# A change to a kernel

A Trainium2 kernel in raw Bass. Each change is traced through the code before it is run; then its result is given, and at the end why.

## The inputs

The reference program's inputs, by name, type and shape:

~~~text
L0_attn_x: float32 [4, 2048, 512]
L0_attn_W_kv_down: float32 [512, 128]
L0_attn_W_k_up: float32 [128, 512]
L0_attn_W_v_up: float32 [128, 512]
L0_attn_W_q: float32 [512, 512]
L0_attn_W_q_rope: float32 [512, 32]
L0_attn_W_k_rope: float32 [128, 32]
L0_attn_W_o: float32 [512, 512]
L0_ffn_W_r: float32 [512, 512]
L0_ffn_W_k: float32 [512, 512]
L0_ffn_W_v: float32 [512, 512]
L0_ffn_mu_r: float32 [512]
L0_ffn_mu_k: float32 [512]
L0_c: float32 [4, 512]
L0_wmod: float32 [512, 3072]
~~~

## The kernel

This version passes the check below. Parts that the changes do not touch are left out, as marked.

~~~python
from contextlib import ExitStack
import concourse.bass as bass
from concourse import mybir
F32 = mybir.dt.float32
F32R = mybir.dt.float32r
BF16 = mybir.dt.bfloat16
ALU = mybir.AluOpType
ACT = mybir.ActivationFunctionType
AX_X = mybir.AxisListType.X
P = 128
NB, T, D = 4, 2048, 512
NH, HD, DR = 16, 32, 32
DC = 128
CH = 512
NCH = NB * T // CH
TCH = T // CH
NC = D // P
TB = CH // P
GH = P // HD
NG = NH // GH
NU = NG * NB
SCALE = (HD + DR) ** -0.5
# ... lines 23 to 26 left out
def waits(eng, *pairs):
    pairs = [(sem, v if isinstance(v, int) else eng.snap(v)) for sem, v in pairs]
    for sem, v in pairs:
        eng.wait_ge(sem, v)
def wait_alone(eng, sem, value, mark):
    eng.wait_ge(sem, value)
    eng.sem_inc(mark, 1)
# ... lines 34 to 37 left out
def setup(nc, keep, dram, scratch, prj):
    with ExitStack() as ctx:
        sb = lambda n, s, d: ctx.enter_context(nc.sbuf_tensor("mod_" + n, s, d))
        sem = lambda n: ctx.enter_context(nc.semaphore("mod_" + n))
# ... lines 42 to 56 left out
        def _(sp):
# ... lines 58 to 64 left out
            sp.dma_start(scratch["gate"], gate[:]).then_inc(gate_stored, 16)
            sp.wait_ge(gate_stored, 16)
        @block.scalar
        def _(act):
# ... lines 69 to 71 left out
            for raw, (hi, lo) in prj["weights"]:
                act.copy(hi[:], raw[:]).then_inc(w_hi, 1)
# ... lines 74 to 88 left out
        def _(dve):
# ... lines 90 to 101 left out
            link(dve.reciprocal(e_t[:], e_t[:]))
            dve.tensor_tensor(s_t[:], c_t[:], e_t[:], ALU.mult).then_inc(s_ready, 1)
# ... lines 104 to 107 left out
            for i, plus in enumerate((0.0, 1.0, 0.0, 1.0)):
                for b in range(NB):
                    dve.tensor_scalar(keep["mod"][:, i, :, b * TCH:(b + 1) * TCH],
                                      ps_col[:, i, :, b:b + 1].broadcast_to([P, NC, TCH]), plus, None, ALU.add)
# ... lines 112 to 114 left out
            link(dve.scalar_tensor_tensor(out=gabs[:], in0=graw[:], scalar=-1.0, in1=graw[:], op0=ALU.mult, op1=ALU.max))
            link(dve.tensor_scalar(graw[:], graw[:], 0.0, 2.0, ALU.is_ge, ALU.mult))
            link(dve.tensor_scalar(graw[:], graw[:], -1.0, None, ALU.add))
            dve.scalar_tensor_tensor(out=gate[:], in0=gabs[:], scalar=0.25, in1=graw[:],
                                     op0=ALU.max, op1=ALU.mult).then_inc(gate_ready, 1)
# ... lines 120 to 156 left out
def projection_buffers(nc, ctx):
    sb = lambda n, s, d: ctx.enter_context(nc.sbuf_tensor("prj_" + n, s, d))
# ... lines 159 to 166 left out
def projection(nc, keep, dram, scratch, prj):
    with ExitStack() as ctx:
        sb = lambda n, s, d: ctx.enter_context(nc.sbuf_tensor("prj_" + n, s, d))
        sem = lambda n: ctx.enter_context(nc.semaphore("prj_" + n))
# ... lines 171 to 181 left out
        q, k = pair("q", [P, NG, CH]), pair("k", [P, NG, CH])
        v_sb = sb("v_sb", [P, NG, TB, P], F32)
# ... lines 184 to 208 left out
        sp_mark, dve_mark = sem("sp_mark"), sem("dve_mark")
        block = ctx.enter_context(nc.Block())
        @block.sync
        def _(sp):
# ... lines 213 to 215 left out
            to = {a: scratch[a].rearrange("(g n) p t -> n p g t", g=NG) for a in ("q_hi", "q_lo", "k_hi", "k_lo")}
            to_v = scratch["v"].rearrange("(g n) p m c -> n p g m c", g=NG)
            to_r = [[scratch[a].rearrange("(g n) p t -> n p g t", g=NG) for a in pr]
                    for pr in (("qr_hi", "kr_hi"), ("qr_lo", "kr_lo"))]
            def body(n, load_x, load_tab):
                if load_x:
                    wait_alone(sp, xn_ready, TB * (n + 1) + TB, sp_mark)
                    sp.dma_start(x_sb[:], x_v[n + 2]).then_inc(x_in, 16)
                wait_alone(sp, hi_ready, len(HI) * n + HI["q3"], sp_mark)
                sp.dma_start(to["q_hi"][n], as_f32(q[0][:])).then_inc(st_q, 16)
                wait_alone(sp, *was_taken("q3", n), sp_mark)
                wait_alone(sp, *was_taken("q2", n), sp_mark)
                wait_alone(sp, *was_taken("q1", n), sp_mark)
                wait_alone(sp, *was_taken("q0", n), sp_mark)
                sp.dma_start(to["q_lo"][n], as_f32(q[1][:])).then_inc(st_q, 16)
                wait_alone(sp, rot_hi, 2 * n + 2, sp_mark)
                if load_tab:
                    sp.dma_start(rot_tab[:], dram["rope"][n + 1]).then_inc(tab_in, 16)
                for j in range(2):
                    sp.dma_start(to_r[0][j][n], as_f32(rot[0][:, j, None, :]).broadcast_to([DR, NG, CH])).then_inc(st_r, 16)
                wait_alone(sp, rot_lo, 2 * n + 2, sp_mark)
                for j in range(2):
                    sp.dma_start(to_r[1][j][n], as_f32(rot[1][:, j, None, :]).broadcast_to([DR, NG, CH])).then_inc(st_r, 16)
                wait_alone(sp, hi_ready, len(HI) * n + HI["k3"], sp_mark)
                sp.dma_start(to["k_hi"][n], as_f32(k[0][:])).then_inc(st_k, 16)
                for g in ("k3", "k2", "k1", "k0"):
                    wait_alone(sp, *was_taken(g, n), sp_mark)
                sp.dma_start(to["k_lo"][n], as_f32(k[1][:])).then_inc(st_k, 16)
                for g in ("v0", "v1", "v2", "v3"):
                    wait_alone(sp, *was_taken(g, n), sp_mark)
# ... lines 246 to 253 left out
        def _(dve):
            for t in taken:
                dve.sem_inc(t, 1)
# ... lines 257 to 265 left out
            def normalise(n, reuse):
                dve.wait_ge(rstd_done, n + 1)
                if reuse:
                    dve.wait_ge(t_ready, NC * n)
                for m in range(TB):
                    dve.tensor_scalar(xn[:, m, :], x_sb[:, m, :], mv[:, m, 0:1], rstd[:, m:m + 1],
                                      ALU.subtract, ALU.mult).then_inc(xn_ready, 1)
            def modulate(n, reuse):
                for c in range(NC):
# ... lines 275 to 277 left out
                    dve.tensor_scalar(h_f[:, c, :], ps_t[:, c, :], keep["mod"][:, 1, c, bass.ds(n, 1)],
                                      keep["mod"][:, 0, c, bass.ds(n, 1)], ALU.mult, ALU.add).then_inc(hf_ready, 1)
            def rotate(g, j, n, reuse):
# ... lines 281 to 284 left out
                dve.tensor_tensor(rot_a[:, j, :], ps[0:DR, b, :], rot_tab[0:DR, :], ALU.mult).then_inc(rot_mul, 1)
                dve.tensor_tensor(rot_b[:, j, :], ps[DR:2 * DR, b, :], rot_tab[DR:2 * DR, :], ALU.mult).then_inc(taken[b], 1)
# ... lines 287 to 297 left out
            def body(n, nxt, reuse):
# ... lines 299 to 306 left out
                if nxt:
                    normalise(n + 1, True)
# ... lines 309 to 318 left out
            normalise(0, False)
# ... lines 320 to 325 left out
        def _(act):
            for s in (st_q, st_k, st_v, st_r):
                act.sem_inc(s, 1)
            def split_h(n, c, reuse):
# ... lines 330 to 332 left out
                act.copy(h[0][:, c, :], h_f[:, c, :]).then_inc(hhi_ready, 1)
            def high_part(g, dst, n, store, per):
# ... lines 335 to 337 left out
                act.copy(dst, ps[:, IDX[g] % 4, :]).then_inc(hi_ready, 1)
            def take_v(m, n):
# ... lines 340 to 342 left out
                act.copy(v_sb[:, :, m, :], ps[:, b, :].rearrange("p (g c) -> p g c", g=NG)).then_inc(taken[b], 1)
            def rotary_high(j, n):
                act.wait_ge(rot_sum, 2 * n + j + 1)
                act.wait_ge(st_r, 64 * n + 1)
                act.copy(rot[0][:, j, :], rot_f[:, j, :]).then_inc(rot_hi, 1)
# ... lines 348 to 441 left out
STEPS = [TB * (j + 1) for j in range(TCH)]
FIRST = [sum(STEPS[:j]) for j in range(TCH)]
NSTEP = sum(STEPS)
# ... lines 445 to 458 left out
def max_pieces(j):
    return [(j, hh, r, kc) for kc in range(j + 1) for hh in range(GH) for r in range(TB)]
def for_next(item):
    return item[0] < 2 or (item[0] == 2 and item[-1] == 0)
def room(s):
    if s == NSTEP:
        return CH // 2
    return step_width(s) * (2 if any(s - FIRST[j] in (2, 3) for j in range(1, TCH)) else 5) // 5
def max_schedule():
    plan = {s: [] for s in range(NSTEP + 1)}
# ... lines 469 to 471 left out
    for items, steps in ((own, range(1, 22)), (ahead, range(23, NSTEP + 1))):
# ... lines 473 to 478 left out
    for j in range(TCH):
        last = max(s for s in plan if pieces[j][-1] in plan[s])
        plan[min(last + 1, NSTEP)].append((j, "turn"))
    return plan
def attention(nc, keep, scratch):
    with ExitStack() as ctx:
        sb = lambda n, s, d: ctx.enter_context(nc.sbuf_tensor("att_" + n, s, d))
        sem = lambda n: ctx.enter_context(nc.semaphore("att_" + n))
        k_a = sb("k_a", [P, GH, T], F32R)
        k_b = sb("k_b", [2 * HD + 1, GH, T], F32R)
        q_a = [sb(f"q_a{j}", [P, GH, CH], F32R) for j in range(TCH)]
        q_b = [sb(f"q_b{j}", [2 * HD + 1, GH, CH], F32R) for j in range(TCH)]
        v = sb("v", [P, TCH, TB, P], F32)
        probs = [sb(f"probs{i}", [P, GH, CH], F32) for i in range(RING)]
        k_next = sb("k_next", [P, GH, CH], F32R)
        sum_g = sb("sum_g", [P, GH, CH], F32)
# ... lines 495 to 501 stand in the diff
        ps_m = ctx.enter_context(nc.psum_tensor("att_ps_m", [P, MBANKS, CH], F32))
        q_in = [sem(f"q_in{j}") for j in range(TCH)]
        k_in = [sem(f"k_in{j}") for j in range(TCH)]
        v_in = [sem(f"v_in{j}") for j in range(TCH)]
        m_in = [sem(f"m_in{j}") for j in range(TCH)]
        scores_ready = sem("scores_ready")
        probs_ready = sem("probs_ready")
        pv_done = sem("pv_done")
# ... lines 510 to 519 stand in the diff
        cleared = sem("cleared")
        PLAN = max_schedule()
        ORDER = [item for s in range(NSTEP + 1) for item in PLAN[s]]
        AHEAD = (max_pieces(0) + [(0, "turn")] + max_pieces(1) + [it for it in max_pieces(2) if for_next(it)]
                 + [(1, "turn")])
        NPIECE = len(ORDER)
        assert NSTEP % RING == 0
        NAHEAD = len(AHEAD)
        SHARES = sum_shares()
        def heads_ready(u, s, hh):
            return GH * (NSTEP * u + s) + hh + 1 + SBANKS
        def future_cleared(u, j, i):
            return TB * (TCH * u + j) + i - TB * j + 1
        def summed(u, j, i):
            return len(SHARES) * (u + 1) + next(n for n, (jj, steps) in enumerate(SHARES) if jj == j and i in steps) + 1
        CLOSED = [j for j in range(TCH) if set(SHARE_OF[j]) != {"T"}]
        def denominators_ready(u, j):
            if j not in CLOSED:
                return pv_done, NSTEP * u + FIRST[j] + STEPS[j] + RING
            return den_ready, len(CLOSED) * u + CLOSED.index(j) + 2
        DEN_AT = {min(FIRST[j] + STEPS[j] + 1, NSTEP): j for j in range(TCH)}
# ... lines 541 to 547 left out
        sp_mark, pool_mark = sem("sp_mark"), sem("pool_mark")
        block = ctx.enter_context(nc.Block())
        @block.sync
        def _(sp):
            heads = {a: scratch[a].rearrange("n (h r) t -> n r h t", h=GH) for a in ("q_hi", "q_lo", "k_hi", "k_lo")}
            def rotary(a, i):
                return scratch[a][i][:, None, :].broadcast_to([DR, GH, CH])
            def load_q(u, j):
                i = TCH * u + j
                for row, src in ((0, heads["q_hi"][i]), (HD, rotary("qr_hi", i)),
                                 (2 * HD, heads["q_hi"][i]), (3 * HD, rotary("qr_hi", i))):
                    sp.dma_start(as_f32(q_a[j][row:row + HD, :, :]), src).then_inc(q_in[j], 16)
                for row, src in ((0, heads["q_lo"][i]), (HD, rotary("qr_lo", i))):
                    sp.dma_start(as_f32(q_b[j][row:row + HD, :, :]), src).then_inc(q_in[j], 16)
            def load_k(u, j):
                i = TCH * u + j
                for row, src in ((0, heads["k_hi"][i]), (HD, rotary("kr_hi", i)),
                                 (2 * HD, heads["k_lo"][i]), (3 * HD, rotary("kr_lo", i))):
                    sp.dma_start(as_f32(k_a[row:row + HD, :, j * CH:(j + 1) * CH]), src).then_inc(k_in[j], 16)
                for row, src in ((0, heads["k_hi"][i]), (HD, rotary("kr_hi", i))):
                    sp.dma_start(as_f32(k_b[row:row + HD, :, j * CH:(j + 1) * CH]), src).then_inc(k_in[j], 16)
            def load_k_next(u):
                i = TCH * u
                for row, src in ((0, heads["k_hi"][i]), (HD, rotary("kr_hi", i)),
                                 (2 * HD, heads["k_lo"][i]), (3 * HD, rotary("kr_lo", i))):
                    sp.dma_start(as_f32(k_next[row:row + HD, :, :]), src).then_inc(kn_in, 16)
            def load_v(u, j):
                sp.dma_start(v[:, j, :, :], scratch["v"][TCH * u + j]).then_inc(v_in[j], 16)
            def place_max(u, j):
                wait_alone(sp, piece_taken, turned(u, j), sp_mark)
# ... lines 578 to 585 stand in the diff
                for j in range(TCH - 1):
                    if j >= 1:
                        place_max(u, j + 1)
                    if nxt:
                        wait_alone(sp, scores_ready, GH * (NSTEP * u + FIRST[j] + STEPS[j]), sp_mark)
                        load_q(u + 1, j)
                    store_o(u, j)
                if nxt:
                    for j in range(TCH):
                        wait_alone(sp, scores_ready, GH * (NSTEP * u + FIRST[TCH - 1] + TB * (j + 1)), sp_mark)
                        load_k(u + 1, j)
                        wait_alone(sp, pv_done, NSTEP * u + FIRST[TCH - 1] + TB * (j + 1) + RING, sp_mark)
                        load_v(u + 1, j)
                        if j == 1:
                            place_max(u + 1, 0)
                    load_q(u + 1, TCH - 1)
                store_o(u, TCH - 1)
                if nxt:
                    place_max(u + 1, 1)
            load_k_next(0)
            for j in range(TCH):
                load_q(0, j)
                load_k(0, j)
                load_v(0, j)
            place_max(0, 0)
            place_max(0, 1)
# ... lines 612 to 618 stand in the diff
            act.sem_inc(o_copied, 1)
            def exponentials(u, j, i):
                s = FIRST[j] + i
                c0 = max(0, i - TB * j) * P
                old = (s - RING) % NSTEP
                for hh in range(GH):
                    act.wait_ge(scores_ready, GH * (NSTEP * u + s) + hh + 1)
                    if hh == 0:
                        need = [(pv_done, NSTEP * u + s + 1)]
                        if SHARE_OF[STEP_OF[old][0]][STEP_OF[old][1]] != "T":
                            need.append((sum_added, summed(u if s >= RING else u - 1, *STEP_OF[old])))
                        waits(act, *need)
                    act.activation(probs[s % RING][:, hh, c0:CH], ps_s[(GH * s + hh) % SBANKS][:, c0:CH], ACT.Exp,
# ... lines 632 to 639 stand in the diff
                        exponentials(u, j, i)
                        if i == 0 and j:
                            take_output(u, j - 1)
                take_output(u, TCH - 1)
            with act.Fori(0, NU) as u:
# ... lines 645 to 653 stand in the diff
                    dve.wait_ge(piece_ready, seq + 1)
                    if item[1] == "turn":
                        dve.tensor_scalar(neg_max[:, j, :], ps_m[0:GH * TB, bank, 0:P], -1.0, None,
                                          ALU.mult).then_inc(piece_taken, 1)
                        continue
                    _, hh, r, kc = item
                    width = CH if kc < j else (r + 1) * P
                    dve.tensor_reduce(piece_max[:, j, hh * TB + r, kc:kc + 1], ps_m[:, bank, 0:width], AX_X,
                                      ALU.max).then_inc(piece_taken, 1)
# ... lines 663 to 682 stand in the diff
                        part = items[len(items) * n // (len(extra) + 1):len(items) * (n + 1) // (len(extra) + 1)]
                        if s == NSTEP:
                            part = items if n == 0 else []
                        maxima(u, part, place)
                        place += len(part)
                        if n < len(extra):
                            extra[n]()
            maxima(0, AHEAD, 0)
            with dve.Fori(0, NU - 1) as u:
                body(u, True)
            body(NU - 1, False)
        @block.gpsimd
        def _(pool):
            pool.sem_inc(sum_added, len(SHARES))
            pool.sem_inc(den_ready, 1)
            pool.memset(as_f32(k_b[2 * HD:2 * HD + 1, :, :]), 1.0).then_inc(ones_ready, 1)
            shares = {(j, steps[-1]): steps for j, steps in SHARES}
            def clear_future(u, j, i):
                at = probs[(FIRST[j] + i) % RING][:, :, (i - TB * j) * P:(i - TB * j + 1) * P]
                pool.affine_select(out=at, in_=at, compare_op=ALU.is_ge, fill=0.0, base=0, pattern=[[0, GH], [1, P]],
                                   channel_multiplier=-1).then_inc(cleared, 1)
            def body(u):
                for j in range(TCH):
                    for i in range(STEPS[j]):
# ... lines 707 to 710 left out
                        if i < TB * j and steps:
                            pool.wait_ge(probs_ready, heads_ready(u, s, GH - 1))
                        if i >= TB * j:
                            wait_alone(pool, probs_ready, heads_ready(u, s, GH - 1), pool_mark)
# ... lines 715 to 723 left out
            with pool.Fori(0, NU) as u:
                body(u)
        @block.tensor
        def _(pe):
            mm = pe.matmul
            pe.sem_inc(pv_done, RING)
            def loads(u):
                return 6 * 16 * (u + 1)
            def maximum(unit, item, place, u):
# ... lines 733 to 738 left out
                if item[1] == "turn":
                    pe.wait_ge(max_ready, TCH * u + j + 1)
                    pe.transpose(ps_m[0:GH * TB, bank, 0:P], row_max[:, j, :], keep["ident_f"][:]).then_inc(piece_ready, 1)
# ... lines 742 to 756 left out
            def scores(u, j, i, hh):
                s = FIRST[j] + i
                at, bank = GH * s + hh, (GH * s + hh) % SBANKS
                c0 = max(0, i - TB * j) * P
                used = at - SBANKS if at >= SBANKS else max(k for k in range(GH * NSTEP) if k % SBANKS == bank) - GH * NSTEP
                need = [(probs_ready, GH * NSTEP * u + used + 1 + SBANKS)]
                if i == 0 and hh == 0:
                    need.append((m_in[j], 16 * u + 16))
                if i == TB * j and hh == 0:
                    need.append((k_in[j], loads(u)))
                waits(pe, *need)
# ... lines 768 to 771 left out
            def over_keys(out, stat, mov, start, stop, c0=0):
                for hh in range(GH):
                    last = mm(out[hh * HD:(hh + 1) * HD, c0:CH], stat(hh), mov[:, hh, c0:CH],
                              start=start, stop=stop, skip_group_check=True)
                return last
            ones = lambda hh: keep["ones32"][:]
            def weighted_values(u, j, i):
                s = FIRST[j] + i
                c0 = max(0, i - TB * j) * P
                if i >= TB * j:
                    pe.wait_ge(cleared, future_cleared(u, j, i))
                else:
                    pe.wait_ge(probs_ready, heads_ready(u, s, GH - 1))
                if i == 0:
                    pe.wait_ge(o_copied, TCH * u + j + 1)
                if i == TB * j:
                    pe.wait_ge(v_in[j], 16 * u + 16)
                last = over_keys(ps_o, lambda hh: v[:, i // TB, i % TB, hh * HD:(hh + 1) * HD], probs[s % RING],
                                 start=(i == 0), stop=(i == STEPS[j] - 1), c0=c0)
# ... lines 791 to 803 stand in the diff
            def body(u, nxt):
                place = NAHEAD
                before = None
                for s in range(NSTEP + 1):
                    j, i = STEP_OF[s] if s < NSTEP else (TCH, 0)
                    parts = [lambda hh=hh: scores(u, j, i, hh) for hh in range(GH) if s < NSTEP]
                    if before:
                        parts.append(lambda: weighted_values(u, *before))
                    items = kept_items(s, nxt)
                    if s == NSTEP:
                        parts = [lambda: None] * (len(items) - 1) + parts
                    for n, part in enumerate(parts):
                        part()
                        for it in items[len(items) * n // len(parts):len(items) * (n + 1) // len(parts)]:
                            maximum(u, it, place, u + 1 if for_next(it) else u)
                            place += 1
                    if DEN_AT.get(s) in CLOSED:
                        close_denominators(u, DEN_AT[s])
                    before = (j, i)
            for place, item in enumerate(AHEAD):
                maximum(0, item, place, 0)
            pe.wait_ge(ones_ready, 1)
            with pe.Fori(0, NU - 1) as u:
                body(u, True)
            body(NU - 1, False)
def feedforward(nc, keep, dram, scratch, out):
    with ExitStack() as ctx:
        sb = lambda n, s, d: ctx.enter_context(nc.sbuf_tensor("ffn_" + n, s, d))
        sem = lambda n: ctx.enter_context(nc.semaphore("ffn_" + n))
        pair = lambda n, s: (sb(n + "_hi", s, F32R), sb(n + "_lo", s, F32R))
        w_o, w_r, w_k, w_v = (pair(n, [P, NC, D]) for n in ("w_o", "w_r", "w_k", "w_v"))
# ... lines 835 to 840 stand in the diff
        x1_kept = sb("x1_kept", [P, TB, D], F32)
        stats = sb("stats", [P, TB, 6], F32)
        mv = sb("mv", [P, TB, 2], F32)
        veps = sb("veps", [P, TB], F32)
        rstd = sb("rstd", [P, TB], F32)
        h2 = sb("h2", [P, NC, 1 + CH], F32)
        diff = sb("diff", [P, NC, CH], F32)
        mix_f = sb("mix_f", [P, 2, 2, CH], F32)
        mix_r, mix_k = pair("mix_r", [P, NC, CH]), pair("mix_k", [P, NC, CH])
        gate_r = sb("gate_r", [P, TB, D], F32)
        relu = sb("relu", [P, 2, CH], F32)
        act_f = sb("act_f", [P, 2, CH], F32)
# ... lines 853 to 864 stand in the diff
        bn_done, mv_done, veps_done, rstd_done = sem("bn_done"), sem("mv_done"), sem("veps_done"), sem("rstd_done")
        xn_ready, t_ready, h2_ready, carry_ready = sem("xn_ready"), sem("t_ready"), sem("h2_ready"), sem("carry_ready")
        diff_ready = sem("diff_ready")
        mix_ready, mix_hi, mix_lo = ([sem(f"{a}_{g}") for g in "rk"] for a in ("mix_ready", "mix_hi", "mix_lo"))
        gate_ready, actf_ready, act_hi, act_lo = (sem(n) for n in ("gate_ready", "actf_ready", "act_hi", "act_lo"))
        y_ready = sem("y_ready")
        GRP = [f"{a}{i}" for a in "rokv" for i in range(4)]
        IDX = {g: i for i, g in enumerate(GRP)}
        def skipped(g, n):
            return 1 if isinstance(n, int) and n == NCH - 1 and g[0] in "kv" else 0
        def ready(g, n):
            return grp_ready, 16 * n + IDX[g] + 5 - 4 * skipped(g, n)
        def bank_free(g, n):
            return taken[IDX[g] % 4], 4 * n + IDX[g] // 4 + 1 - skipped(g, n)
        def was_taken(g, n):
            return taken[IDX[g] % 4], 4 * n + IDX[g] // 4 + 2 - skipped(g, n)
        def o_ready(m, n):
            return (grp_ready, m + 1) if isinstance(n, int) and n == 0 else ready(f"o{m}", n - 1)
        def o_taken(m, n):
            return (taken[m], 1) if isinstance(n, int) and n == 0 else was_taken(f"o{m}", n - 1)
        dve_mark, pool_mark, sp_mark = sem("dve_mark"), sem("pool_mark"), sem("sp_mark")
        block = ctx.enter_context(nc.Block())
        @block.sync
        def _(sp):
# ... lines 889 to 898 stand in the diff
            sp.dma_start(x_sb[:], x_v[0]).then_inc(x_in, 16)
            sp.dma_start(gate[:], scratch["gate"][None].broadcast_to([P, NB, 2, D])).then_inc(gate_in, 16)
# ... lines 901 to 916 stand in the diff
                body(n, True)
            body(NCH - 2, False)
            body(NCH - 1, False)
            sp.wait_ge(y_stored, 16 * NCH + 1)
        @block.vector
        def _(dve):
            dve.sem_inc(x1_copied, 1)
            dve.sem_inc(y_ready, 1)
            dve.memset(h2[:], 0.0).then_inc(carry_ready, 1)
            def weight_low(i):
                w = (w_o, w_r, w_k, w_v)[i]
                dve.wait_ge(w_hi, i + 1)
                dve.tensor_tensor(w[1][:], ps_t[:] if i else w_raw[0][:], as_f32(w[0][:]), ALU.subtract).then_inc(w_lo, 1)
            def attention_out(n):
                b = n // TCH
                dve.wait_ge(x1_copied, TB * n + 1)
                for m in range(TB):
                    dve.wait_ge(*o_ready(m, n))
                    dve.tensor_tensor(x1[:, m, :], ps[:, m, :], gate[:, bass.ds(b, 1), 0, :].rearrange("p o d -> p (o d)"),
                                      ALU.mult).then_inc(taken[m], 1)
# ... lines 937 to 945 left out
            def normalise(n):
                dve.wait_ge(rstd_done, n + 1)
                for m in range(TB):
                    dve.tensor_scalar(xn[:, m, :], x1[:, m, :], mv[:, m, 0:1], rstd[:, m:m + 1],
                                      ALU.subtract, ALU.mult).then_inc(xn_ready, 1)
            def carry(n, reuse):
# ... lines 952 to 954 left out
                dve.tensor_scalar(h2[:, :, 0:1], h2[:, :, CH:CH + 1], keep["carry_flag"][:, bass.ds(n, 1)], None,
                                  ALU.mult).then_inc(carry_ready, 1)
                dve.wait_ge(carry_ready, n + 2)
            def modulate(n, c):
                dve.wait_ge(t_ready, NC * n + c + 1)
                dve.tensor_scalar(h2[:, c, 1:1 + CH], ps_t[:, c, :], keep["mod"][:, 3, c, bass.ds(n, 1)],
                                  keep["mod"][:, 2, c, bass.ds(n, 1)], ALU.mult, ALU.add).then_inc(h2_ready, 1)
# ... lines 962 to 966 left out
            def mix(n, c, j):
# ... lines 968 to 971 left out
                dve.scalar_tensor_tensor(out=mix_f[:, c % 2, j, :], in0=diff[:, c, :], scalar=mu[:, j, c:c + 1],
                                         in1=h2[:, c, 0:CH], op0=ALU.mult, op1=ALU.add).then_inc(mix_ready[j], 1)
            def mix_low(n, c, j):
                dst = (mix_r, mix_k)[j]
                dve.wait_ge(mix_hi[j], NC * n + c + 1)
                dve.tensor_tensor(dst[1][:, c, :], mix_f[:, c % 2, j, :], as_f32(dst[0][:, c, :]),
# ... lines 978 to 1000 left out
                dve.tensor_scalar(relu[:, m % 2, :], ps[:, m, :], 0.0, None, ALU.max).then_inc(taken[m], 1)
            def value_out(n, m):
                dve.wait_ge(*ready(f"v{m}", n))
                dve.wait_ge(gate_ready, TB * n + m + 1)
                dve.tensor_tensor(gate_r[:, m, :], ps[:, m, :], gate_r[:, m, :], ALU.mult).then_inc(taken[m], 1)
            def body(n, nxt):
                if nxt:
                    attention_out(n + 1)
                    layernorm(n + 1)
                for m in range(NC):
                    key_relu(n, m)
                    if m == 1 and nxt:
                        normalise(n + 1)
                if nxt:
                    carry(n + 1, True)
                    token_shift(n + 1, lambda m: value_out(n, m))
# ... lines 1017 to 1022 stand in the diff
            dve.wait_ge(gate_in, 16)
            attention_out(0)
            layernorm(0)
            weight_low(3)
# ... lines 1027 to 1032 stand in the diff
            body(NCH - 1, False)
        @block.scalar
# ... lines 1035 to 1042 stand in the diff
                for c in range(NC):
                    act.wait_ge(mix_ready[j], NC * n + c + 1)
                    act.copy(dst[0][:, c, :], mix_f[:, c % 2, j, :]).then_inc(mix_hi[j], 1)
            def keep_x1(n):
                act.wait_ge(y_stored, 16 * n + 1)
                for m in range(TB):
                    act.wait_ge(x1_ready, TB * n + m + 1)
                    act.copy(x1_kept[:, m, :], x1[:, m, :]).then_inc(x1_copied, 1)
            def key_high(n, m):
                act.wait_ge(actf_ready, NC * n + m + 1)
                act.copy(kact[0][:, m, :], act_f[:, m % 2, :]).then_inc(act_hi, 1)
            def body(n, nxt, after):
                for m in range(TB):
                    act.wait_ge(*ready(f"r{m}", n))
                    act.wait_ge(y_ready, TB * n + 1)
                    act.activation(gate_r[:, m, :], ps[:, m, :], ACT.Sigmoid).then_inc(taken[m], 1)
                keep_x1(n)
# ... lines 1060 to 1065 left out
                if nxt:
                    mix_high(n + 1, 0)
                    if after:
                        act.wait_ge(*ready("v3", n))
                        split_attention(n + 2)
                    mix_high(n + 1, 1)
            act.wait_ge(w_in[0], 16)
            act.copy(w_o[0][:], w_raw[0][:]).then_inc(w_hi, 1)
            split_attention(0)
            for i, w in enumerate((w_r, w_k, w_v)):
                act.wait_ge(w_turned, NC * (i + 1))
                act.copy(w[0][:], ps_t[:]).then_inc(w_hi, 1)
            mix_high(0, 0)
            act.wait_ge(grp_ready, 4)
            split_attention(1)
            mix_high(0, 1)
            with act.Fori(0, NCH - 2) as n:
                body(n, True, True)
            body(NCH - 2, True, False)
# ... lines 1085 to 1090 stand in the diff
                    pool.tensor_tensor(att[1][:, g, :], att_f[:, g, :], as_f32(att[0][:, g, :]), ALU.subtract).then_inc(att_lo, 1)
            def residual(n):
                for m in range(TB):
                    pool.wait_ge(x_in, 16 * n + 16)
                    pool.wait_ge(*o_taken(m, n))
                    pool.tensor_tensor(x1[:, m, :], x1[:, m, :], x_sb[:, m, :], ALU.add).then_inc(x1_ready, 1)
            def inv_std(n):
                pool.wait_ge(veps_done, n + 1)
                pool.tensor_tensor(rstd[:], veps[:], keep["minus_half"][:], ALU.pow).then_inc(rstd_done, 1)
            def body(n, nxt, after):
                b = n // TCH
                for m in range(TB):
                    wait_alone(pool, *was_taken(f"r{m}", n), pool_mark)
                    pool.tensor_tensor(gate_r[:, m, :], gate_r[:, m, :],
                                       gate[:, bass.ds(b, 1), 1, :].rearrange("p o d -> p (o d)"), ALU.mult).then_inc(gate_ready, 1)
                if nxt:
                    residual(n + 1)
                    inv_std(n + 1)
# ... lines 1109 to 1124 stand in the diff
            body(NCH - 2, True, False)
            body(NCH - 1, False, False)
        @block.tensor
        def _(pe):
            mm = pe.matmul
            def token_rows(g, act_pair, w, m, n, low_ready):
                pe.wait_ge(*bank_free(g, n))
                for c in range(NC):
                    if m == 0:
                        pe.wait_ge(low_ready, NC * n + c + 1)
                    last = three_pass(mm, ps[:, m, :], [a[:, c, m * P:(m + 1) * P] for a in act_pair],
                                      [a[:, c, :] for a in w], first=(c == 0), last=(c == NC - 1))
                last.then_inc(grp_ready, 1)
            def attention_out(n, reuse):
                pe.wait_ge(att_lo, NG * n + NG)
                for m in range(TB):
                    if reuse:
                        pe.wait_ge(*bank_free(f"o{m}", n - 1))
                    for c in range(NG):
                        last = three_pass(mm, ps[:, m, :], [a[:, c, m * P:(m + 1) * P] for a in att],
                                          [a[:, c, :] for a in w_o], first=(c == 0), last=(c == NG - 1))
# ... lines 1146 to 1183 left out
            pe.wait_ge(w_lo, 4)
            transposes(0, False)
            with pe.Fori(0, NCH - 1) as n:
                body(n, True)
            body(NCH - 1, False)
def rope_table():
    import numpy as np
    inv_freq = (np.float32(1.0) / np.float32(10000.0) ** (np.arange(0, DR, 2, dtype=np.float32) / np.float32(DR))).astype(np.float32)
    angle = np.outer(np.arange(T, dtype=np.float32), inv_freq).astype(np.float32).T
    cos, sin = np.cos(angle), np.sin(angle)
    rows = np.concatenate([cos, cos, -sin, sin], axis=0).astype(np.float32)
    chunks = rows.reshape(2 * DR, TCH, CH).transpose(1, 0, 2)
    return np.ascontiguousarray(np.tile(chunks, (NB, 1, 1)))
def adaln_block(nc, dram, out):
    def scratch_of(name, shape):
        return nc.dram_tensor(name, shape, F32, kind="Internal").ap()
# ... lines 1200 to 1205 stand in the diff
    with ExitStack() as ctx:
        sb = lambda n, s, d: ctx.enter_context(nc.sbuf_tensor(n, s, d))
        keep = {
            "ident_f": sb("ident_f", [P, P], F32), "ident_b": sb("ident_b", [P, P], BF16),
            "mask_kq": sb("mask_kq", [P, P], BF16), "mask_qk": sb("mask_qk", [P, P], BF16),
            "ones32": sb("ones32", [P, HD], F32), "minus_half": sb("minus_half", [P, TB], F32),
            "carry_flag": sb("carry_flag", [P, NCH], F32),
            "mod": sb("mod", [P, 4, NC, NCH], F32),
        }
        with ExitStack() as first:
            prj = projection_buffers(nc, first)
            setup(nc, keep, dram, scratch, prj)
            projection(nc, keep, dram, scratch, prj)
        attention(nc, keep, scratch)
        feedforward(nc, keep, dram, scratch, out)
_INS = {
# ... lines 1222 to 1244 left out
~~~

## The check

Each version is built for the chip and then run in the instruction-level simulator with its race detector on. The run must end, and the outputs must be finite and agree with the reference within bounds. A version can fail by a data race, a semaphore race, a deadlock, NaN or inf, wrong values, a read of memory that it has not written, or a refusal by the build. The simulator fills memory that was never written with NaN and refuses most reads of bytes that still belong to an earlier tile. The race detector takes semaphore waits and drains, with what follows from them, as order. Queue order serves between TensorE's matmuls and transposes, except in the row-tile case below; on another engine it does not order a compute instruction's write after an earlier compute instruction's read, whatever the distance. It also counts as data races, when nothing orders them, two engines on one PSUM bank and 32-partition quadrant, reads included; two matmuls from different row tiles of one tiling mode into one bank and quadrant; and two Pool instructions in which different Q7 cores both read or both write the same 16 partitions, the cores being counted from each operand's start partition. A wait on an engine's compute instruction covers its earlier compute instructions. Most reads of SBUF or PSUM bytes last written under another tensor's name are refused, padding included.

## Change 1, to the kernel above

~~~diff
--- before.py
+++ after.py
@@ -495,7 +495,7 @@
         piece_max = sb("piece_max", [P, TCH, GH * TB, TCH], F32)
         row_max = sb("row_max", [P, TCH, GH * TB], F32)
         neg_max = sb("neg_max", [GH * TB, TCH, P], F32R)
-        o_raw, rden, o_sb = (sb(n, [P, CH], F32) for n in ("o_raw", "rden", "o_sb"))
+        o_sb, den_sb = ([sb(f"{n}{i}", [P, CH], F32) for i in range(2)] for n in ("o_sb", "den_sb"))
         ps_s = [ctx.enter_context(nc.psum_tensor(f"att_ps_s{i}", [P, CH], F32)) for i in range(SBANKS)]
         ps_o = ctx.enter_context(nc.psum_tensor("att_ps_o", [P, CH], F32))
         ps_d = ctx.enter_context(nc.psum_tensor("att_ps_d", [P, CH], F32))
@@ -510,10 +510,9 @@
         sum_added = sem("sum_added")
         o_copied = sem("o_copied")
         den_ready = sem("den_ready")
-        rden_ready = sem("rden_ready")
+        den_copied = sem("den_copied")
+        o_stored, den_stored = ([sem(f"{n}_stored{i}") for i in range(2)] for n in ("o", "den"))
         kn_in = sem("kn_in")
-        o_ready = sem("o_ready")
-        o_stored = sem("o_stored")
         piece_ready, piece_taken = sem("piece_ready"), sem("piece_taken")
         max_ready = sem("max_ready")
         ones_ready = sem("ones_ready")
@@ -578,8 +577,10 @@
                 sp.dma_start(as_f32(q_b[j][2 * HD:2 * HD + 1, :, :]).rearrange("o h (r t) -> o (h r) t", t=P),
                              as_f32(neg_max[:, j, :])).then_inc(m_in[j], 16)
             def store_o(u, j):
-                wait_alone(sp, o_ready, TCH * u + j + 2, sp_mark)
-                sp.dma_start(scratch["o"][TCH * u + j], o_sb[:]).then_inc(o_stored, 16)
+                wait_alone(sp, o_copied, TCH * u + j + 2, sp_mark)
+                sp.dma_start(scratch["o"][TCH * u + j], o_sb[j % 2][:]).then_inc(o_stored[j % 2], 16)
+                wait_alone(sp, den_copied, TCH * u + j + 2, sp_mark)
+                sp.dma_start(scratch["den"][TCH * u + j], den_sb[j % 2][0:P:HD, :]).then_inc(den_stored[j % 2], 16)
             def body(u, nxt):
                 if nxt:
                     load_k_next(u + 1)
@@ -612,7 +613,8 @@
             with sp.Fori(0, NU - 1) as u:
                 body(u, True)
             body(NU - 1, False)
-            sp.wait_ge(o_stored, 16 * NU * TCH + 1)
+            for stored in o_stored + den_stored:
+                sp.wait_ge(stored, 16 * NU * TCH // 2 + 1)
         @block.scalar
         def _(act):
             act.sem_inc(probs_ready, SBANKS)
@@ -632,8 +634,8 @@
                                    scale=SCALE).then_inc(probs_ready, 1)
             def take_output(u, j):
                 act.wait_ge(pv_done, NSTEP * u + FIRST[j] + STEPS[j] + RING)
-                act.wait_ge(o_ready, TCH * u + j + 1)
-                act.copy(o_raw[:], ps_o[:]).then_inc(o_copied, 1)
+                act.wait_ge(o_stored[j % 2], 16 * (2 * u + j // 2) + 1)
+                act.copy(o_sb[j % 2][:], ps_o[:]).then_inc(o_copied, 1)
             def body(u):
                 for j in range(TCH):
                     for i in range(STEPS[j]):
@@ -645,9 +647,9 @@
                 body(u)
         @block.vector
         def _(dve):
-            dve.sem_inc(o_ready, 1)
-            dve.sem_inc(o_stored, 1)
-            dve.sem_inc(rden_ready, TB)
+            for stored in o_stored + den_stored:
+                dve.sem_inc(stored, 1)
+            dve.sem_inc(den_copied, 1)
             def maxima(u, items, place):
                 for n, item in enumerate(items):
                     j, seq, bank = item[0], NPIECE * u + place + n, (place + n) % MBANKS
@@ -663,20 +665,14 @@
                     if item == max_pieces(j)[-1]:
                         dve.wait_ge(piece_taken, seq + 1)
                         dve.tensor_reduce(row_max[:, j, :], piece_max[:, j, :, 0:j + 1], AX_X, ALU.max).then_inc(max_ready, 1)
-            def invert(u, j, r):
-                if r == 0:
-                    waits(dve, denominators_ready(u, j), (o_ready, TCH * u + j + 1))
-                dve.reciprocal(rden[:, r * P:(r + 1) * P], ps_d[:, r * P:(r + 1) * P]).then_inc(rden_ready, 1)
-            def normalise(u, j):
-                waits(dve, (rden_ready, TB * (TCH * u + j + 2)), (o_copied, TCH * u + j + 2), (o_stored, 16 * (TCH * u + j) + 1))
-                dve.tensor_tensor(o_sb[:], o_raw[:], rden[:], ALU.mult).then_inc(o_ready, 1)
+            def take_denominators(u, j):
+                waits(dve, denominators_ready(u, j), (den_stored[j % 2], 16 * (2 * u + j // 2) + 1))
+                dve.tensor_copy(den_sb[j % 2][:], ps_d[:]).then_inc(den_copied, 1)
             def body(u, nxt):
                 place = NAHEAD
                 extras = {s: [] for s in range(NSTEP + 1)}
                 for s, j in DEN_AT.items():
-                    for r in range(TB):
-                        extras[min(s + 1 + r // 2, NSTEP)].append(lambda j=j, r=r: invert(u, j, r))
-                    extras[min(s + 2, NSTEP)].append(lambda j=j: normalise(u, j))
+                    extras[min(s + 1, NSTEP)].append(lambda j=j: take_denominators(u, j))
                 for s in range(NSTEP + 1):
                     items, extra = kept_items(s, nxt), extras[s]
                     for n in range(len(extra) + 1):
@@ -791,13 +787,13 @@
                 if SHARE_OF[j][i] == "T":
                     first = i == SHARE_OF[j].index("T")
                     if first:
-                        pe.wait_ge(rden_ready, TB * (TCH * u + j + 1))
+                        pe.wait_ge(den_copied, TCH * u + j + 1)
                     last = over_keys(ps_d, ones, probs[s % RING], start=first,
                                      stop=(j not in CLOSED and i == STEPS[j] - 1), c0=c0)
                 last.then_inc(pv_done, 1)
             def close_denominators(u, j):
                 if "T" not in SHARE_OF[j]:
-                    pe.wait_ge(rden_ready, TB * (TCH * u + j + 1))
+                    pe.wait_ge(den_copied, TCH * u + j + 1)
                 pe.wait_ge(sum_added, summed(u, j, SHARE_OF[j].rindex("G")))
                 last = over_keys(ps_d, ones, sum_g, start=("T" not in SHARE_OF[j]), stop=True)
                 last.then_inc(den_ready, 1)
@@ -835,6 +831,7 @@
         mu = sb("mu", [P, 2, NC], F32)
         gate = sb("gate", [P, NB, 2, D], F32)
         att_f = sb("att_f", [P, NG, CH], F32)
+        att_r = sb("att_r", [P, NG // 2, CH], F32)
         att = pair("att", [P, NG, CH])
         x_sb = sb("x_sb", [P, TB, D], F32)
         x1 = sb("x1", [P, TB, D], F32)
@@ -853,12 +850,14 @@
         ps_t = ctx.enter_context(nc.psum_tensor("ffn_ps_t2", [P, NC, CH], F32))
         ps = ctx.enter_context(nc.psum_tensor("ffn_ps_ffn", [P, 4, CH], F32))
         xn = diff
+        den = mix_f[:, 0, :, :].rearrange("p j t -> p (j t)")
         w_raw = (diff, x1, x1_kept, gate_r)
         kact = att
         w_in = [sem(f"w_in_{a}") for a in "orkv"]
         w_turned, w_hi, w_lo, mu_in, gate_in = (sem(n) for n in ("w_turned", "w_hi", "w_lo", "mu_in", "gate_in"))
         att_in, x_in, y_stored = sem("att_in"), sem("x_in"), sem("y_stored")
         att_hi, att_lo = sem("att_hi"), sem("att_lo")
+        den_in, rden_ready, rden_stored, att_r_in, att_scaled = (sem(n) for n in ("den_in", "rden_ready", "rden_stored", "att_r_in", "att_scaled"))
         grp_ready = sem("grp_ready")
         taken = [sem(f"taken{s}") for s in range(4)]
         x1_ready, x1_copied = sem("x1_ready"), sem("x1_copied")
@@ -889,10 +888,17 @@
             x_v = dram["x"].rearrange("b (t m p) d -> (b t) p m d", m=TB, p=P)
             y_v = out.rearrange("b (t m p) d -> (b t) p m d", m=TB, p=P)
             att_v = scratch["o"].rearrange("(g n) p t -> n p g t", g=NG)
+            rden_v = scratch["rden"].rearrange("(g n) h t -> n h g t", g=NG)
+            flat = {a: scratch[a].rearrange("s (k h) t -> (s k) (h t)", k=2) for a in ("den", "rden")}
+            def load_reciprocals(n, half):
+                for h in range(GH):
+                    sp.dma_start(att_r[h * HD:(h + 1) * HD, :, :],
+                                 rden_v[n][h][None, 2 * half:2 * half + 2, :].broadcast_to([HD, 2, CH])).then_inc(att_r_in, 16)
             def load_weight(i):
                 name = ("w_o", "w_r", "w_k", "w_v")[i]
                 sp.dma_start(w_raw[i][:], dram[name].rearrange("(c p) n -> p c n", p=P)).then_inc(w_in[i], 16)
             load_weight(1)
+            sp.dma_start(den[:], flat["den"]).then_inc(den_in, 16)
             load_weight(0)
             sp.dma_start(att_f[:], att_v[0]).then_inc(att_in, 16)
             load_weight(2)
@@ -901,16 +907,28 @@
             load_weight(3)
             sp.dma_start(mu[:, 0, :], dram["mu_r"].rearrange("(c p) -> p c", p=P), allow_slow_non_contiguous=True).then_inc(mu_in, 16)
             sp.dma_start(mu[:, 1, :], dram["mu_k"].rearrange("(c p) -> p c", p=P), allow_slow_non_contiguous=True).then_inc(mu_in, 16)
+            sp.wait_ge(rden_ready, 1)
+            sp.dma_start(flat["rden"], den[:]).then_inc(rden_stored, 16)
+            sp.wait_ge(rden_stored, 16)
+            load_reciprocals(0, 0)
+            sp.wait_ge(att_scaled, 2)
+            load_reciprocals(0, 1)
             sp.wait_ge(att_lo, NG)
             sp.dma_start(att_f[:], att_v[1]).then_inc(att_in, 16)
+            load_reciprocals(1, 0)
+            sp.wait_ge(att_scaled, NG + 2)
+            load_reciprocals(1, 1)
             sp.wait_ge(x1_ready, TB)
             sp.dma_start(x_sb[:], x_v[1]).then_inc(x_in, 16)
             def body(n, ahead):
                 if ahead:
                     wait_alone(sp, att_lo, NG * (n + 2), sp_mark)
                     sp.dma_start(att_f[:], att_v[n + 2]).then_inc(att_in, 16)
+                    load_reciprocals(n + 2, 0)
                     wait_alone(sp, x1_ready, TB * (n + 2), sp_mark)
                     sp.dma_start(x_sb[:], x_v[n + 2]).then_inc(x_in, 16)
+                    wait_alone(sp, att_scaled, NG * (n + 2) + 2, sp_mark)
+                    load_reciprocals(n + 2, 1)
                 wait_alone(sp, y_ready, TB * n + TB + 1, sp_mark)
                 sp.dma_start(y_v[n], x1_kept[:]).then_inc(y_stored, 16)
             with sp.Fori(0, NCH - 2) as n:
@@ -1017,6 +1035,8 @@
                 else:
                     for m in range(TB):
                         value_out(n, m)
+            dve.wait_ge(den_in, 16)
+            dve.reciprocal(den[:], den[:]).then_inc(rden_ready, 1)
             weight_low(0)
             weight_low(1)
             weight_low(2)
@@ -1027,6 +1047,7 @@
             normalise(0)
             carry(0, False)
             dve.wait_ge(mu_in, 32)
+            dve.wait_ge(rden_stored, 16)
             token_shift(0, lambda m: None)
             with dve.Fori(0, NCH - 1) as n:
                 body(n, True)
@@ -1035,8 +1056,8 @@
         def _(act):
             act.sem_inc(y_stored, 1)
             def split_attention(n):
-                act.wait_ge(att_in, 16 * n + 16)
                 for g in range(NG):
+                    act.wait_ge(att_scaled, NG * n + g + 1)
                     act.copy(att[0][:, g, :], att_f[:, g, :]).then_inc(att_hi, 1)
             def mix_high(n, j):
                 dst = (mix_r, mix_k)[j]
@@ -1085,6 +1106,12 @@
             body(NCH - 1, False, False)
         @block.gpsimd
         def _(pool):
+            def scale_attention(n, half):
+                pool.wait_ge(att_in, 16 * n + 16)
+                pool.wait_ge(att_r_in, 16 * GH * (2 * n + half + 1))
+                for g in range(2):
+                    att_g = att_f[:, 2 * half + g, :]
+                    pool.tensor_tensor(att_g, att_g, att_r[:, g, :], ALU.mult).then_inc(att_scaled, 1)
             def low_attention(n):
                 for g in range(NG):
                     pool.wait_ge(att_hi, NG * n + g + 1)
@@ -1109,16 +1136,23 @@
                 for m in range(NC):
                     pool.wait_ge(act_hi, NC * n + m + 1)
                     pool.tensor_tensor(kact[1][:, m, :], act_f[:, m % 2, :], as_f32(kact[0][:, m, :]), ALU.subtract).then_inc(act_lo, 1)
+                if after:
+                    scale_attention(n + 2, 0)
                 for m in range(TB):
                     pool.wait_ge(*was_taken(f"v{m}", n))
                     pool.wait_ge(x1_copied, TB * n + m + 2)
                     pool.tensor_tensor(x1_kept[:, m, :], x1_kept[:, m, :], gate_r[:, m, :], ALU.add).then_inc(y_ready, 1)
                 if after:
+                    scale_attention(n + 2, 1)
                     low_attention(n + 2)
+            scale_attention(0, 0)
+            scale_attention(0, 1)
             pool.wait_ge(gate_in, 16)
             low_attention(0)
             residual(0)
             inv_std(0)
+            scale_attention(1, 0)
+            scale_attention(1, 1)
             low_attention(1)
             with pool.Fori(0, NCH - 2) as n:
                 body(n, True, True)
@@ -1200,6 +1234,7 @@
     slots = NG * NCH
     scratch = {a: scratch_of("s_" + a, (slots, P, CH)) for a in ("q_hi", "q_lo", "k_hi", "k_lo", "o")}
     scratch["v"] = scratch_of("s_v", (slots, P, TB, P))
+    scratch["den"], scratch["rden"] = (scratch_of("s_" + a, (slots, GH, CH)) for a in ("den", "rden"))
     scratch["gate"] = scratch_of("s_gate", (NB, 2, D))
     for a in ("qr_hi", "qr_lo", "kr_hi", "kr_lo"):
         scratch[a] = scratch_of("s_" + a, (slots, DR, CH))
~~~

### Trace

1. The diff, hunk by hunk.
   - Attention buffers: `o_raw`, `rden` and `o_sb` become `o_sb[2]` and `den_sb[2]`.
   - Semaphores: `rden_ready`, `o_ready` and the single `o_stored` go; `den_copied`, `o_stored[2]` and `den_stored[2]` come.
   - SP: `store_o` sends raw output and four denominator rows; final waits change.
   - ACT: `take_output` writes `o_sb[j % 2]`.
   - DVE: start increments change; `invert`/`normalise` become `take_denominators`.
   - PE: the guard on `ps_d` becomes `den_copied`.
   - Feedforward buffers: `att_r` is new, `den` is a view of `mix_f`, and five semaphores come.
   - SP: denominators are loaded, reciprocals stored and then loaded in halves.
   - DVE: one reciprocal, and a `rden_stored` wait before `token_shift(0)`.
   - ACT: `split_attention` waits for `att_scaled`. Pool: `scale_attention` is placed in prologue and body.
   - DRAM: `den` and `rden`, each (64, 4, 512).

2. Does attention space fit? `k_a`, `k_b`, `q_a`, `q_b` take 4 × 32768 = 131072 B. `v`, `k_next`, `sum_g` add 24576; the four new buffers 8192; `piece_max`, `row_max`, `neg_max` 3328; `keep` 2512. That is 169680 plus RING × 8192. RING is not printed. RING 5 gives 210640, under the about 208 KiB left by the Trainium skill's SBUF page (224 less 16 KiB). RING 8 would already have overflowed before the change, which adds only 2048 B.

3. Does feedforward space fit? Weights 65536; `gate` 16384; `att_f` 8192; `att_r` 4096; `att` 16384; `x_sb`, `x1`, `x1_kept` 24576; `diff`, `mix_f`, `gate_r` 24576; `mix_r`, `mix_k` 32768; `h2` 8208; `relu`, `act_f` 8192; small tensors 192; `keep` 2512. The total is 211616 B, leaving about 1,200 B. Padding of the few small tensors does not consume that.

4. Can ACT overwrite `o_sb` under a store? `act.wait_ge(o_stored[j % 2], 16 * (2 * u + j // 2) + 1)`: u=0 gives 1, 1, 17, 17; u=1 gives 33, 33, 49, 49. The DVE supplies the first 1 on each, and each store adds 16. The next store on a parity needs an `o_copied` that already waited for the previous one, so one DMA per semaphore is in flight. The end value is 32 × 16 + 1 = 513, equal to `16 * NU * TCH // 2 + 1` with NU=16. The denominator stores count identically.

5. Can PE write `ps_d` while DVE reads it? DVE waits for `denominators_ready(u, j)` and then copies the bank. PE's first write for (u,j) waits for `den_copied >= TCH*u+j+1`: 1 from the start increment, 2 after copy (0,0), 64 before the last. Both PE entries, first "T" and `close_denominators` without "T", carry it. `ps_o` keeps its `o_copied` guard with the same numbers. No bank overlap.

6. Does the attention queue order deadlock? FIRST is 0, 4, 12, 24. Copies stand at steps 6, 14, 26, 40, in j order. `take_output(u,2)` needs `store_o(u,0)`, queued on SP after loads that need only steps 0–3; `take_output(u+1,1)` needs `store_o(u,3)`, which follows waits on unit u work and `place_max(u+1,0)`. The old `store_o` already needed both output and denominator. No cycle appears.

7. Are rows and shapes right? `over_keys` writes head hh to rows hh*32 onward, and `0:P:HD` picks rows 0, 32, 64, 96 into `[4,512]`. The step is in dim 0, where the DMA page puts partitions. `flat` merges 64×2 by 2×512 into `[128,1024]`, matching `den`. `rden_v[n][h]` gives `[g,t]`; two g are broadcast to `[32,2,512]` at rows h*32. `att_f` has the same head rows.

8. Who writes `den` first, and who overwrites it? The DMA writes it, DVE waits `den_in` 16 and inverts in place, SP waits `rden_ready` 1, stores and waits `rden_stored` 16 before any `rden` read. The bytes are `mix_f[:, 0]`, first rewritten by `token_shift(0)`, which stands after `dve.wait_ge(rden_stored, 16)`. Attention's denominator stores were awaited at its end.

9. Is `att_r` reused too early? Half 0 needs `att_r_in` 64, half 1 needs 128; (1,0) needs 192. SP loads half 1 after `att_scaled` 2, and (1,0) after `att_lo` 4, which follows `att_hi` 4 and thus `att_scaled` 4. In the body, `att_lo >= NG*(n+2)` covers scaling of n+1, and `NG*(n+2)+2` covers half 0 of n+2. At n=13, chunk 15 needs 64 × 32 = 2048, exactly the total. All four DMAs are needed for each multiple.

10. Is `att_f` safe under in-place scaling? Pool waits `att_in`, ACT waits `att_scaled` per g, Pool subtracts only after `att_hi`, and SP reloads after `att_lo`. ACT's removed `att_in` wait is implied. Pool operands are full 128-partition SBUF tensors, so Q7 ownership agrees.

11. Does the prologue block? SP waits for `att_scaled` 6 before `x_v[1]`. Pool reaches `scale_attention(1,0)` after `residual(0)` and `inv_std(0)`; those use `x_v[0]`, weights and gate issued earlier. Nothing there needs `x_v[1]`.

12. Does the steady body block? SP waits for `att_scaled NG*(n+2)+2` before storing y(n). Pool reaches that half after `act_hi` of n; `keep_x1(n)` needs y(n-1) and `x1_ready` of n, which Pool's `residual(n)` raised in the previous trip or the prologue. The half's DMA precedes this wait. That closes.

13. A harder question: ACT's `split_attention(n+2)` now needs half 1, which Pool scales after `was_taken("v3", n)`, hence after DVE `value_out(n,3)`. ACT runs `mix_high(n+1,1)` only after the split. If DVE ran `mix_low(n+1,c,1)` before `value_out(n,3)`, the four would form a cycle; if value outputs come before the first such wait, none exists. The body of `token_shift` is left out and decides this. The printed lines show no order that closes the cycle.

14. Weighing: buffer, DRAM and semaphore counts agree. The riskiest new access is the reciprocal view over `mix_f`, closed by `dve.wait_ge(rden_stored, 16)`. The remaining doubt is the hang of step 13, resting on unseen lines, ahead of the narrow space margin. The forecast is a pass, with that reserve.

Verdict before the run: it passes the check (chance of passing: 68 in 100).

### Result

The version passed the check. It also gave the right result on a Trainium2 chip.

## Why change 1 passed

A near version failed with a semaphore race:

~~~text
SemaphoreRace: DVE (I-3275) waits for semaphore $170 att_den_stored >= 48, which can be met by SP (I-1445) (incremented it to 48) and also by SP (I-1492) (incremented it to 64): on hardware the wait may pass after either.
~~~

From that version to this one (the hunks that bear on the fault; 2 others are left out):

~~~diff
--- before.py
+++ after.py
@@ -511,7 +511,7 @@
         o_copied = sem("o_copied")
         den_ready = sem("den_ready")
-        den_copied, den_stored = sem("den_copied"), sem("den_stored")
+        den_copied = sem("den_copied")
+        o_stored, den_stored = ([sem(f"{n}_stored{i}") for i in range(2)] for n in ("o", "den"))
         kn_in = sem("kn_in")
-        o_stored = sem("o_stored")
         piece_ready, piece_taken = sem("piece_ready"), sem("piece_taken")
         max_ready = sem("max_ready")
@@ -579,7 +579,7 @@
             def store_o(u, j):
                 wait_alone(sp, o_copied, TCH * u + j + 2, sp_mark)
-                sp.dma_start(scratch["o"][TCH * u + j], o_sb[j % 2][:]).then_inc(o_stored, 16)
+                sp.dma_start(scratch["o"][TCH * u + j], o_sb[j % 2][:]).then_inc(o_stored[j % 2], 16)
                 wait_alone(sp, den_copied, TCH * u + j + 2, sp_mark)
-                sp.dma_start(scratch["den"][TCH * u + j], den_sb[j % 2][0:P:HD, :]).then_inc(den_stored, 16)
+                sp.dma_start(scratch["den"][TCH * u + j], den_sb[j % 2][0:P:HD, :]).then_inc(den_stored[j % 2], 16)
             def body(u, nxt):
                 if nxt:
@@ -648,6 +648,6 @@
         @block.vector
         def _(dve):
-            dve.sem_inc(o_stored, 32)
-            dve.sem_inc(den_stored, 32)
+            for stored in o_stored + den_stored:
+                dve.sem_inc(stored, 1)
             dve.sem_inc(den_copied, 1)
             def maxima(u, items, place):
@@ -667,5 +667,5 @@
                         dve.tensor_reduce(row_max[:, j, :], piece_max[:, j, :, 0:j + 1], AX_X, ALU.max).then_inc(max_ready, 1)
             def take_denominators(u, j):
-                waits(dve, denominators_ready(u, j), (den_stored, 16 * (TCH * u + j + 1)))
+                waits(dve, denominators_ready(u, j), (den_stored[j % 2], 16 * (2 * u + j // 2) + 1))
                 dve.tensor_copy(den_sb[j % 2][:], ps_d[:]).then_inc(den_copied, 1)
             def body(u, nxt):
~~~

The place where this design could most easily break is the two-buffer store: DVE must not refill `den_sb[j % 2]` until the store that reads it has landed, while the other buffer's store may be in flight.

The near version counted both buffers on one `den_stored`. It started at 32, so `16 * (TCH * u + j + 1)` first blocks at u=0, j=2, with 48. The message shows SP raising it to 48 and then 64; likely these are the stores of j=0 and j=1. Nothing makes the second wait for the first to land or for DVE's wait on 48 to pass, so the wait on 48 can be met by either.

The Trainium skill's DMA page gives the rule: a DMA's semaphore gets up to 16 separate increments, so two in flight on one semaphore can fill each other's count. It wants one semaphore per in-flight slot. The message reports that hazard.

Here `den_stored[j % 2]` starts at 1 and DVE waits for `16 * (2 * u + j // 2) + 1`, which is 17 at u=0, j=2. Only the j=0 store can bring that: the j=2 store stands behind `wait_alone(sp, den_copied, TCH * u + j + 2, sp_mark)`, value 4, reached only after this copy. The near version on a chip: not run.

The trace in hindsight. The forecast was right. Step 4 decided it: the values 1, 1, 17, 17 and 33, 33, 49, 49, and one DMA in flight per semaphore, are exactly what the near version lacked. It worked this out for the output store and carried it to the denominators in one sentence; the recount agrees, 32 × 16 + 1 = 513. Step 14 ranked the `mix_f` view as the riskiest access, though the near failure lay in the store semaphores.



Step 2 rested on an unprinted RING and step 3 on a guess about padding; the build settles that both fit. Step 13 rested on the left-out body of `token_shift`; the run ended, so that possible cycle does not occur.

To carry over. When one buffer fed to DMA stores becomes two, check each wait on a completion semaphore, by finding what holds every store that it does not count until that wait has passed or until the stores that it counts have landed.
